# A change to a kernel

A Trainium2 kernel in raw Bass. Each change is traced through the code before it is run; then its result is given, and at the end why.

## The inputs

The reference program's inputs, by name, type and shape:

~~~text
x: float32 [12500, 32]
src: int32 [412500]
dst: int32 [412500]
edge_type_86: int32 [412500]
L0_gnn_attn_w: float32 [64]
L1_gnn_weight: float32 [16, 32, 32]
L1_gnn_w_comp: float32 [86, 16]
L1_gnn_self_loop_weight: float32 [32, 32]
L1_gnn_A1_w: float32 [32, 32]
L1_gnn_A1_b: float32 [32]
L1_gnn_A2_w: float32 [32, 32]
L1_gnn_A2_b: float32 [32]
L1_gnn_rel_emb: float32 [86, 32]
~~~

## The kernel

This version passes the check below. Parts that the changes do not touch are left out, as marked.

~~~python
from contextlib import ExitStack
import concourse.bass as bass
from concourse import mybir
fp32 = mybir.dt.float32
bf16 = mybir.dt.bfloat16
u32 = mybir.dt.uint32
ALU = mybir.AluOpType
ACT = mybir.ActivationFunctionType
AX = mybir.AxisListType
P = 128
N, D, E = 12500, 32, 412500
RELS, BASES = 86, 16
J = 98
NP = P * J
K = 62
GROUPS = 52
T = K * GROUPS
EP = P * T
EB = 512
NEB = EP // EB
SB = 14
SH = SB // 2
# ... lines 23 to 25 left out
KT = T - GROUPS1 * K1
NB = 4
QUADS = GROUPS // NB
F0 = D + 2
W0 = D + 2
R8 = 16
RP = -(-RELS // R8)
SLOTS = RP * R8
# ... lines 34 to 36 left out
STORED = (RP - 1) * W1 + M1 + (RELS - (RP - 1) * R8) * D
CN = 3 * D + SLOTS
CHUNKS = 7
TB = 3
JQ = J // CHUNKS
WC = RELS * D + CN
PB = 512 // D
BIG = 1.0e38
FAR = 4.0e6
SLOPE = 0.01
EPS = 1e-5
assert 2 * (GROUPS - NB + 1) == J and PB == R8 and GROUPS1 % 2 == 0 and 0 < KT < K1
assert E <= EP and T * (P - 1) < E and N <= NP and EP % EB == 0 and J % SB == 0
class Order:
    def __init__(self, engine, sem):
        self.engine, self.sem, self.count = engine, sem, 0
    def done(self, ins):
        ins.then_inc(self.sem, 1)
        self.count += 1
        self.engine.wait_ge(self.sem, self.count)
def build(nc, x, src, dst, etype, attn_w, weight, w_comp, self_w, a1_w, a1_b, a2_w, a2_b, rel_emb, out):
    def dram(name, shape, dt=fp32):
        return nc.dram_tensor(name, shape, dt, kind="Internal").ap()
# ... lines 60 to 65 left out
    feat0_d = dram("layer0_rows", (NP, F0))
# ... lines 67 to 73 left out
    with ExitStack() as ctx:
        def sb(name, shape, dt=fp32):
            return ctx.enter_context(nc.sbuf_tensor(name, shape, dt))
        def sem(name):
            return ctx.enter_context(nc.semaphore(name))
        cont = sb("same_dst_as_before", [P, T])
        xt = sb("x_nodes", [P, J, D])
        h = sb("h_nodes", [P, J, D])
        agg = sb("aggregate_nodes", [P, J, W0])
# ... lines 83 to 96 left out
        ident = sb("identity", [P, P])
# ... lines 98 to 109 left out
        idx = sb("edge_row_index", [P, NB, K], u32)
# ... lines 111 to 113 left out
        cbase_u = sb("chunk_base_u", [P, 1], u32)
        prev, cnt, full, thr, cbase, cedge, y0init, mnew, mcar, e1, e2, cneg = (one[:, i:i + 1] for i in range(12))
        ylast = sb("last_y_hat", [P, D])
        rel_u = sb("slot_u", [P, R8], u32)
        slots = sb("slot", [P, R8])
        rel = sb("relation_of_edge", [P, 2, K1], u32)
        crow = sb("carry_row", [P, 2 * D])
# ... lines 121 to 123 left out
        LOW = 25800
        AW = LOW + T
        arena = sb("arena", [P, AW])
        sdst_e = arena[:, LOW:AW]
        def view(at, shape, dt=None):
            n = 1
            for s in shape:
                n *= s
            assert at + n <= AW
            v = arena[:, at:at + n]
            if dt is not None:
                v = v.bitcast(dt)
                shape = shape[:-1] + [shape[-1] * (2 if dt == bf16 else 1)]
            if len(shape) == 2:
                v = v.rearrange("p (a b) -> p a b", b=shape[1])
            if len(shape) == 3:
                v = v.rearrange("p (a b c) -> p a b c", b=shape[1], c=shape[2])
            return v
        place_at = [0]
        def take(shape, dt=None):
            v = view(place_at[0], shape, dt)
            n = 1
            for size in shape:
                n *= size
            place_at[0] += n
            return v
# ... lines 150 to 155 left out
        sq0 = sdst_e[:, 0:J * D].rearrange("p (j c) -> p j c", c=D)
        rowi = eti
        z0 = view(0, [T])
        place_at[0] = 0
        g0_from_top = view(LOW - NB * K * F0, [NB, K, F0])
        g0 = [g0_from_top[:, NB - 1 - b, :, :] for b in range(NB)]
        feat0 = agg[:, :, :].rearrange("p j c -> p (j c)")[:, 0:J * F0].rearrange("p (j c) -> p j c", c=F0)
        r0 = take([K, W0])
        r0t = take([D + 1, K + 1])
        x0x = take([D + 1, K + 1])
        e0 = take([K])
        el0 = take([K])
        neg0 = take([K])
        tm0 = take([K])
        d0 = take([2 * K])
        ct = take([3 * P])
        cy = take([P])
        cn = take([P])
        cd = take([2 * P])
        cf = take([P])
        tb = view(0, [TB, RP, W1])
        place_at[0] = TB * RP * W1
        hsp = take([J + 1, P], bf16)
        hT = take([TB, P], bf16)
        centered = zeros[:, 0:JQ * D].rearrange("p (j c) -> p j c", c=D)
        squares = zeros[:, JQ * D:2 * JQ * D].rearrange("p (j c) -> p j c", c=D)
        place_at[0] = 0
# ... lines 183 to 195 left out
        ps = ctx.enter_context(nc.psum_tensor("ps", [P, 8, 512], fp32))
        counted = ps[:, 6:8, :].rearrange("p b c -> p (b c)")[:, 0:NEB]
        nidp = ps[:, 7, 512 - J:512]
        by_column = ps[:, 0:7, :].rearrange("p b c -> p (b c)")
        hrow = by_column[:, 0:T].bitcast(u32)
        z0p = by_column[:, 0:T]
        rest = by_column[0:D + 1, 0:WC]
        b0t = ps[:, 0:5, :].rearrange("p b c -> p (b c)")[:, 0:(D + 1) * (K + 1)].rearrange(
            "p (c k) -> p c k", k=K + 1)
        x0b = ps[:, 5, 0:K]
        sdp = ps[:, 6, 0:K]
        neg0p, slope0 = (ps[:, 7, i * K:(i + 1) * K] for i in range(2))
        m0 = ps[:, 7, 2 * K:4 * K + 2].rearrange("p (a k) -> p a k", a=2)
        zp = ps[:, 0:2, :].rearrange("p b c -> p (b c)")[:, 0:D * (K1 + 1)].rearrange("p (c k) -> p c k", k=K1 + 1)
        msp = zp
        zp_tail = ps[:, 0:2, :].rearrange("p b c -> p (b c)")[:, 0:D * (KT + 1)].rearrange(
# ... lines 212 to 221 left out
        s_pool_init = sem("s_pool_init")
# ... lines 223 to 240 left out
        s_sq = sem("s_sq")
# ... lines 242 to 246 left out
        s_feat0 = sem("s_feat0")
        s_feat0_d = sem("s_feat0_d")
# ... lines 249 to 255 left out
        s_idx0 = [sem(f"s_idx0_{i}") for i in range(NB)]
        s_g0 = [sem(f"s_g0_{i}") for i in range(NB)]
        s_g0_free = sem("s_g0_free")
        s_d0 = sem("s_d0")
        s_x0 = sem("s_x0")
        s_sde = sem("s_sde")
        s_sdp = sem("s_sdp")
        s_scan0 = sem("s_scan0")
        s_r0 = sem("s_r0")
        s_r0_d = [sem(f"s_r0_d{i}") for i in range(NB)]
# ... lines 266 to 314 left out
        STEP = 2 * TB
        ready = [0] + list(range(TB + 1, J - 1, STEP)) + [J]
        PARTS = len(ready) - 1
# ... lines 318 to 320 left out
        AHEAD = 2 * JQ
        ZEROED = 16 * (GROUPS + J // 2)
        INDEX, START = 10, 10
# ... lines 324 to 327 left out
        def edges(ap, lo, hi):
            return ap[lo * T:hi * T].rearrange("(p t) -> p t", t=T)
        def nodes(ap, lo, hi):
            return ap[lo * J:hi * J, :].rearrange("(p j) c -> p j c", j=J)
        def flat(ap):
            return ap.rearrange("p c k -> p (c k)")
        def by_edge(ap):
            return ap[:, :, 1:].rearrange("p c k -> p k c")
        def spread(ap, shape):
            return ap.unsqueeze(len(ap.shape)).to_broadcast(shape)
        block = ctx.enter_context(nc.Block())
        @block.sync
        def _(sp):
# ... lines 341 to 348 left out
            def load_edges(tile, ap, landed):
                ap = ap.bitcast(u32)
                for lo, hi in cuts:
                    sp.dma_start(tile[lo:hi, :], edges(ap, lo, hi)).then_inc(landed, 16)
                sp.dma_start(tile[whole:P, 0:e_rest],
                             ap[whole * T:E].rearrange("(p t) -> p t", p=1)).then_inc(landed, 16)
            load_edges(srci, src, s_src_in)
            load_edges(dsti, dst, s_in)
            sp.wait_ge(s_feat0, 1)
            sp.dma_start(feat0_d.rearrange("(p j) c -> p j c", j=J), feat0).then_inc(s_feat0_d, 16)
            load_edges(eti, etype, s_in)
            sp.wait_ge(s_src_in, 4 * 16)
            src_c = src_d.rearrange("(p t) c -> p (t c)", t=T)
            sp.dma_start(src_c, srci).then_inc(s_src_d, 16)
            sp.wait_ge(s_sdst, 1)
            sp.dma_start(sdst_d.rearrange("(p j) c -> p (j c)", j=J), small[:, :]).then_inc(s_sdst_d, 16)
            sp.wait_ge(s_dstf, 1)
            dst_chunks = dst_d.rearrange("(p t) c -> p (t c)", t=T)
            sp.dma_start(dst_chunks, dstf).then_inc(s_dst_d, 16)
            sp.wait_ge(s_dst_d, 16)
            sp.dma_start(prev[1:P, :], dst_chunks[0:P - 1, T - 1:T],
                         allow_slow_non_contiguous=True).then_inc(s_prev, 16)
            sp.dma_start(last_d.rearrange("(k c) -> k c", c=1),
                         dst_d.rearrange("(k e) c -> k (e c)", e=EB)[:, EB - 1:EB],
                         allow_slow_non_contiguous=True).then_inc(s_last_d, 16)
            sp.wait_ge(s_last_d, 16)
            sp.dma_start(samples, last_d.partition_broadcast(P)).then_inc(s_samples, 16)
# ... lines 376 to 398 left out
            sp.dma_start(end_d[1:1 + P].rearrange("(p j) -> p j", j=1), end[:, J - 1:J],
                         allow_slow_non_contiguous=True).then_inc(s_end_d, 16)
            sp.wait_ge(s_end_d, 32)
            sp.dma_start(start[:, 0:1], end_d[0:P].rearrange("(p j) -> p j", j=1),
                         allow_slow_non_contiguous=True).then_inc(s_start, 16)
            row_c = row_d.rearrange("(p t) c -> p (t c)", t=T)
            sp.wait_ge(s_z0_d, 16 * J)
# ... lines 406 to 411 left out
            for to, parts in ((wa, (middle, low, high)), (wb, (low, high, middle))):
                for i, part in enumerate(parts):
                    sp.dma_start(to[(i + 1) * D:(i + 2) * D, :], part[0:D, :]).then_inc(s_wplaced, 16)
            sp.wait_ge(s_src_d, 16)
            z1_h = z1_d.rearrange("(p k t) c -> p k (t c)", p=P, t=K // 2)
            r0_c = r0_d.rearrange("(p t) c -> p t c", t=T)
            def store0(b, g, turn):
                sp.wait_ge(s_r0, g + 1)
                sp.dma_start(r0_c[:, bass.ds(g * K, K), :], r0).then_inc(s_r0_d[b], 16)
                sp.wait_ge(s_r0_d[b], 16 * turn)
                sp.sem_inc(s_r0_free, 1)
                sp.dma_start(z1_h[:, bass.ds(g * 2, 2), :], zeros[:, :].unsqueeze(1).to_broadcast([P, 2, K * D // 2])) \
                    .then_inc(s_zero1_d, 16)
            t_j = table_d.rearrange("(p j r) c -> p j (r c)", j=J, r=RP)
            def clear_unused(g):
                sp.dma_start(t_j[:, bass.ds(g * 2, 2), STORED:RP * W1],
                             zeros[:, 0:RP * W1 - STORED].unsqueeze(1).to_broadcast([P, 2, RP * W1 - STORED])) \
                    .then_inc(s_zero1_d, 16)
            for it in range(0, QUADS - 1):
                for b in range(NB):
                    store0(b, NB * it + b, it + 1)
                    clear_unused(NB * it + b)
                    sp.dma_start(idx[:, b, :], src_c[:, bass.ds((NB * it + b + NB) * K, K)]).then_inc(s_idx0[b], 16)
            for b in range(NB):
                store0(b, GROUPS - NB + b, QUADS)
                if b == 0:
                    clear_unused(GROUPS - NB)
            for b in range(2):
                sp.wait_ge(s_g0[b], 16 * K * QUADS)
                sp.dma_start(idx[:, b, 0:K1], row_c[:, b * K1:(b + 1) * K1]).then_inc(s_idx1[b], 16)
            def store_table(b, n):
                sp.wait_ge(s_ev_act, 6 * n + 12)
                sp.wait_ge(s_ev_dve, 3 * n + 6)
                sp.dma_start(t_j[:, bass.ds(n, 1), 0:STORED].rearrange("p a c -> p (a c)"),
                             tb[:, b, :, :].rearrange("p r c -> p (r c)")[:, 0:STORED]).then_inc(s_tb[b], 16)
# ... lines 447 to 461 left out
            def load1(at, k=K1):
                sp.dma_start(z1[:, 0:k, :], z1_c[:, bass.ds(at, k), :]).then_inc(s_z1, 16)
            def load_rel(b, at, k=K1):
                sp.dma_start(rel[:, b, 0:k], rel_c[:, bass.ds(at, k)]).then_inc(s_rel[b], 16)
            def store1(b, g, turn, k=K1):
                sp.wait_ge(s_r1, g + 1)
                sp.dma_start(r1_c[:, bass.ds(g * K1, k), :], r1[:, 0:k, :]).then_inc(s_r1_d[b], 16)
                sp.wait_ge(s_r1_d[b], 16 * turn)
                sp.sem_inc(s_r1_free, 1)
# ... lines 471 to 506 left out
            sp.wait_ge(s_zero1_d, ZEROED)
            sp.wait_ge(s_feat0_d, 16)
            sp.wait_ge(s_sdst_d, 16)
            sp.wait_ge(s_yhat_d, 16)
            sp.wait_ge(s_cfix_d, 32)
        @block.gpsimd
        def _(pool):
            def gather(tile, table, index, done):
                pool.indirect_dma_start(tile, None, table, bass.IndirectOffsetOnAxis(ap=index, axis=0)) \
                    .then_inc(done, 16)
            pool.iota(nid_u[:, :], [[1, J]], base=0, channel_multiplier=J).then_inc(s_pool_init, 1)
            pool.iota(cbase_u[:, :], [[0, 1]], base=0, channel_multiplier=T).then_inc(s_pool_init, 1)
            pool.iota(rel_u[:, :], [[1, R8]], base=0, channel_multiplier=0).then_inc(s_pool_init, 1)
            pool.memset(ident[:, :], 0.0).then_inc(s_pool_init, 1)
            pool.wait_ge(s_pool_init, 4)
            pool.affine_select(out=ident[:, :], in_=ident[:, :], compare_op=ALU.not_equal, fill=1.0,
                               base=0, pattern=[[-1, P]], channel_multiplier=1).then_inc(s_pool_init, 1)
            pool.wait_ge(s_feat0_d, 16)
            def first0(b, lo=0, hi=K):
                pool.wait_ge(s_idx_first, 1)
                for k in range(lo, hi):
                    gather(g0[b][:, k, :], feat0_d, idx[:, b, k:k + 1], s_g0[b])
# ... lines 529 to 543 left out
            def score_at_start(j):
                pool.indirect_dma_start(z0_d, bass.IndirectOffsetOnAxis(ap=scat[:, j:j + 1], axis=0),
                                        small[:, j:j + 1], None, bounds_check=EP - 1, oob_is_err=False) \
                    .then_inc(s_z0_d, 16)
# ... lines 548 to 554 left out
            for it in range(1, QUADS):
                for b in range(NB):
                    pool.wait_ge(s_idx0[b], 16 * it)
                    pool.wait_ge(s_g0_free, NB * it + b - 1)
                    pool.nop(nofuse=True)
                    for k in range(K):
                        gather(g0[b][:, k, :], feat0_d, idx[:, b, k:k + 1], s_g0[b])
            def fix(rows, width, all_stored, groups, turn):
                pool.wait_ge(all_stored, groups + 1)
                gather(crow[:, 0:width], rows, cedge_u[:, 0:1], s_crow)
                pool.wait_ge(s_cfix, turn)
                pool.indirect_dma_start(rows, bass.IndirectOffsetOnAxis(ap=cedge_u[:, 0:1], axis=0),
                                        cfix[:, 0:width], None).then_inc(s_cfix_d, 16)
                pool.wait_ge(s_cfix_d, 16 * turn)
            fix(r0_d, W0, s_r0_free, GROUPS, 1)
# ... lines 570 to 603 left out
        def _(act):
            for i, at in enumerate(halves):
                act.wait_ge(s_centered, i + 1)
                act.activation(sq0[:, at, :], feat0[:, at, 0:D], ACT.Square).then_inc(s_sq, 1)
            for i, at in enumerate(halves):
                act.wait_ge(s_var, i + 1)
                act.activation(rstd[:, at], small[:, at], ACT.Sqrt).then_inc(s_std, 1)
            act.wait_ge(s_in, 8 * 16)
            act.activation(dstf, dsti, ACT.Copy).then_inc(s_dstf, 1)
            act.wait_ge(s_pool_init, 5)
            act.activation(identb[:, :], ident[:, :], ACT.Copy).then_inc(s_identb, 1)
            act.wait_ge(s_wps, 1)
            per = 5
            for q in range(0, D, per):
                n = min(per, D - q)
                act.activation(wall[0:D, 0:RELS * D].rearrange("i (r o) -> i o r", o=D)[:, q:q + n, :],
                               ps[0:D, q // per, 0:n * RELS].rearrange("i (o r) -> i o r", r=RELS),
                               ACT.Copy).then_inc(s_wrel, 1)
            act.activation(wall[:, RELS * D + 3 * D:RELS * D + 3 * D + RELS], ps[0:D + 1, 6, 2 * RELS:3 * RELS], ACT.Copy).then_inc(s_wrel, 1)
            act.wait_ge(s_wrel, 8)
            act.wait_ge(s_w, 160)
            act.activation(rest, wall[:, :], ACT.Copy).then_inc(s_wrel, 1)
            act.wait_ge(s_wparts, 1)
            act.wait_ge(s_z0, 16)
            act.activation(z0p, z0, ACT.Copy).then_inc(s_z0p, 1)
            act.wait_ge(s_sde, 1)
            act.activation(sdp, sdst_e[:, 0:K], ACT.Copy).then_inc(s_sdp, 1)
            def soft0(g, u, more):
                b = u % 2
                act.wait_ge(s_d0, g + 1)
                act.activation(x0b, d0[:, K:2 * K], ACT.Exp)
                act.activation(x0x[:, :, 1:K + 1], d0[:, 0:K].unsqueeze(1).to_broadcast([P, D + 1, K]), ACT.Exp) \
                    .then_inc(s_x0, 1)
                if more:
                    act.activation(sdp, sdst_e[:, bass.ds((g + 1) * K, K)], ACT.Copy).then_inc(s_sdp, 1)
                act.wait_ge(s_r0_free, g + 1)
                act.activation(r0[:, :, D + 1], m0[:, b, 1:K + 1], ACT.Copy)
                act.wait_ge(s_scan0, g + 1)
                act.activation(r0[:, :, 0:D + 1], by_edge(r0t), ACT.Copy).then_inc(s_r0, 1)
            for it in range(0, QUADS - 1):
                for u in range(NB):
                    soft0(NB * it + u, u, True)
            for u in range(NB):
                soft0(GROUPS - NB + u, u, u < NB - 1)
            act.wait_ge(s_cd, 1)
            act.activation(cd[0:D + 1, :], cd[0:D + 1, :], ACT.Exp).then_inc(s_cx, 1)
            act.wait_ge(s_ce, 1)
            act.activation(one[:, 9:11], one[:, 9:11], ACT.Exp).then_inc(s_cex, 1)
            def root(c):
                at = slice(ready[c], ready[c + 1])
                act.wait_ge(s_sqrt_in, 1 + c)
                act.activation(rstd[:, at], small[:, at], ACT.Sqrt).then_inc(s_sqrt, 1)
            root(0)
            act.sem_inc(s_ev_act, 6)
            def take_transposed(b):
                act.activation(hT[:, b, :], ps[:, 7, 0:2 * P], ACT.Copy).then_inc(s_hT, 1)
            act.wait_ge(s_tp, 1)
            take_transposed(0)
            def slot(n, b):
# ... lines 663 to 666 left out
                for q in (0, 2, 4):
                    act.wait_ge(s_pbank, 6 * n + q + 1)
                    act.activation(tb[:, b, q, M1:W1], ps[:, q, :], ACT.Copy).then_inc(s_ev_act, 1)
                act.wait_ge(s_pnode, n + 2)
                act.activation(tb[:, b, :, X1:M1], ps[:, 6, 0:2 * D].unsqueeze(1).to_broadcast([P, RP, 2 * D]),
                               ACT.Copy).then_inc(s_ev_act, 1)
                act.activation(tb[:, b, :, 0:X1], ps[:, 6, 3 * D:CN].rearrange("p (r a) -> p r a", a=R8),
                               ACT.Copy).then_inc(s_ev_act, 1)
                act.activation(yhat[:, bass.ds(n, 1), :].rearrange("p a c -> p (a c)"), ps[:, 6, 2 * D:3 * D],
                               ACT.Copy).then_inc(s_ev_act, 1)
            for c in range(PARTS):
                if c == 1:
# ... lines 679 to 687 left out
            def relation(b, turn, k=K1):
                act.wait_ge(s_rel[b], 16 * turn)
                act.activation(relp[b][:, 0:k], rel[:, b, 0:k], ACT.Copy)
            def y_starts(g, k=K1, same=contx, y=zp):
                act.activation(same[:, :, 1:], cont[:, bass.ds(g * K1, k)].unsqueeze(1).to_broadcast([P, D, k]),
                               ACT.Copy)
                act.activation(y[:, :, 0], ylast[:, :], ACT.Copy)
                act.wait_ge(s_z1, 16 * (g + 1))
                act.activation(by_edge(y), z1[:, 0:k, :], ACT.Copy).then_inc(s_zp, 1)
            def edges1(g, b, turn, k=K1, scanned=r1t, k_next=K1, same=contx, y=zp):
                act.wait_ge(s_lg, g + 1)
                act.activation(th[:, 0:k], lg[:, 0:k], ACT.Tanh, scale=float(D) ** -0.5).then_inc(s_th, 1)
                act.wait_ge(s_r1_free, g + 1)
                act.activation(r1[:, 0:k, D:2 * D], g1[:, b, 0:k, X1 + D:M1], ACT.Copy).then_inc(s_self, 1)
                if turn is not None:
                    relation(1 - b, turn, k_next)
                act.wait_ge(s_scan1, g + 1)
                if turn is not None:
                    y_starts(g + 1, k_next, same, y)
                act.activation(r1[:, 0:k, 0:D], by_edge(scanned), ACT.Copy).then_inc(s_r1, 1)
            act.wait_ge(s_yl, 1)
            relation(0, 1)
# ... lines 710 to 717 left out
        def _(pe):
            pe.wait_ge(s_w, 160)
            pe.wait_ge(s_kblk, 1)
            bas = basis.rearrange("b (i o) -> b i o", o=D)
            for q in range(D):
                nc.tensor.matmul(ps[0:D, q // 5, q % 5 * RELS:(q % 5 + 1) * RELS], bas[:, :, q], comp_t[:, :],
                                 start=True, stop=True)
            nc.tensor.matmul(ps[0:D + 1, 6, 2 * RELS:3 * RELS], a1b[:, :], rel_t[:, :], start=True, stop=True) \
                .then_inc(s_wps, 1)
            pe.wait_ge(s_pool_init, 5)
            pe.wait_ge(s_wrel, 8)
            pe.wait_ge(s_cin, 1)
            for i in range(3):
                ins = nc.tensor.transpose(ps[0:D + 1, 0, i * P:(i + 1) * P], cin[:, i, :], ident[:, :])
            ins.then_inc(s_ct, 1)
            pe.wait_ge(s_cback, 1)
            nc.tensor.transpose(ps[:, 1, 0:D + 1], cn[0:D + 1, :], ident[0:D + 1, 0:D + 1])
            nc.tensor.transpose(ps[:, 1, D + 1:2 * D + 2], cy[0:D + 1, :], ident[0:D + 1, 0:D + 1]) \
                .then_inc(s_cb, 1)
            pe.wait_ge(s_h1, 1)
            pe.wait_ge(s_identb, 1)
            pe.wait_ge(s_wplaced, 9 * 16)
            def transpose_slot(n):
                parts = hsp[:, bass.ds(n, 1), :].rearrange("p a c -> p (a c)")
                for i in range(2):
                    ins = nc.tensor.matmul(ps[:, 7, i * P:(i + 1) * P], parts[:, i * P:(i + 1) * P], identb[:, :],
                                           start=True, stop=True)
                ins.then_inc(s_tp, 1)
            transpose_slot(0)
            pe.nop(nofuse=True).then_inc(s_pnode, 1)
            def slot(n, b):
                pe.wait_ge(s_hT, n + 1)
                pe.nop(nofuse=True)
                transpose_slot(n + 1)
                for q in range(6):
                    if q % 2 == 0:
                        pe.wait_ge(s_ev_act, 6 * n + q // 2 + 1)
                    else:
                        pe.wait_ge(s_ev_dve, 3 * n + q // 2 + 1)
                    wide = min(PB, RELS - q * PB) * D
                    at = slice(q * 512, q * 512 + wide)
                    nc.tensor.matmul(ps[:, q, 0:wide], hT[:, b, 0:P], wa[:, at], start=True, stop=False)
                    nc.tensor.matmul(ps[:, q, 0:wide], hT[:, b, P:2 * P], wb[:, at], start=False, stop=True) \
                        .then_inc(s_pbank, 1)
                pe.wait_ge(s_ev_act, 6 * n + 6)
                at = slice(RELS * D, WC)
                nc.tensor.matmul(ps[:, 6, 0:CN], hT[:, b, 0:P], wa[:, at], start=True, stop=False)
# ... lines 765 to 767 left out
            for c in range(PARTS):
                pe.wait_ge(s_h1, c + 1)
                count = cols[c + 1] - cols[c]
                for it in range(0, count // TB):
                    for u in range(TB):
                        slot(cols[c] + TB * it + u, u)
                for u in range(count % TB):
                    slot(cols[c] + count // TB * TB + u, u)
            pe.wait_ge(s_cin, 2)
            for i in range(2):
                ins = nc.tensor.transpose(ps[0:D, 0, i * P:(i + 1) * P], cin[:, i, 0:D], ident[:, :])
            ins.then_inc(s_ct, 1)
            pe.wait_ge(s_cback, 2)
            nc.tensor.transpose(ps[:, 1, 0:D], cn1[0:D, :], ident[0:D, 0:D]).then_inc(s_cb, 1)
        @block.vector
        def _(v):
# ... lines 784 to 793 left out
            v.memset(wall[:, RELS * D + 3 * D + RELS:WC], 0.0)
            v.memset(wall[D:D + 1, RELS * D + D:RELS * D + 2 * D], 0.0)
            v.memset(wall[D:D + 1, 0:RELS * D], 0.0).then_inc(s_set, 1)
            v.memset(feat0[:, :, D:D + 1], 1.0)
            v.wait_ge(s_pool_init, 3)
            v.tensor_copy(slots[:, :], rel_u[:, :])
            v.tensor_copy(nid[:, :], nid_u[:, :])
            done(v.tensor_copy(cbase, cbase_u[:, :]))
            roots = [0]
            def layer_norm(at, count, xc, sq, to):
                sm, wide = small[:, at], [P, count, D]
                done(v.tensor_reduce(sm, xt[:, at, :], AX.X, ALU.add))
                done(v.tensor_scalar(sm, sm, -1.0 / D, None, ALU.mult))
                done(v.tensor_tensor(xc, xt[:, at, :], spread(sm, wide), ALU.add))
                done(v.tensor_tensor(sq, xc, xc, ALU.mult))
                done(v.tensor_reduce(sm, sq, AX.X, ALU.add))
                v.tensor_scalar(sm, sm, 1.0 / D, EPS, ALU.mult, ALU.add).then_inc(s_sqrt_in, 1)
                roots[0] += 1
                v.wait_ge(s_sqrt, roots[0])
                done(v.reciprocal(sm, rstd[:, at]))
                return v.scalar_tensor_tensor(out=to, in0=xc, scalar=0.0, in1=spread(sm, wide), op0=ALU.max,
                                              op1=ALU.mult)
            v.wait_ge(s_x, 5 * 16)
            h0 = feat0[:, :, 0:D]
            for at in halves:
                done(v.tensor_reduce(small[:, at], xt[:, at, :], AX.X, ALU.add))
                done(v.tensor_scalar(small[:, at], small[:, at], -1.0 / D, None, ALU.mult))
                v.tensor_tensor(h0[:, at, :], xt[:, at, :], spread(small[:, at], [P, J // 2, D]), ALU.add) \
                    .then_inc(s_centered, 1)
            for i, at in enumerate(halves):
                v.wait_ge(s_sq, i + 1)
                done(v.tensor_reduce(small[:, at], sq0[:, at, :], AX.X, ALU.add))
                v.tensor_scalar(small[:, at], small[:, at], 1.0 / D, EPS, ALU.mult, ALU.add).then_inc(s_var, 1)
# ... lines 827 to 831 left out
            v.wait_ge(s_src_in, 4 * 16)
            v.tensor_copy(idx[:, :, :].rearrange("p b k -> p (b k)"), srci[:, 0:NB * K]).then_inc(s_idx_first, 1)
            def weighted(half):
                w = wattn[:, half * D:(half + 1) * D].unsqueeze(1).to_broadcast([P, J, D])
                done(v.tensor_tensor(sq0, h0, w, ALU.mult))
            weighted(0)
            v.tensor_reduce(feat0[:, :, D + 1], sq0, AX.X, ALU.add).then_inc(s_feat0, 1)
            v.wait_ge(s_feat0, 1)
            weighted(1)
            v.tensor_reduce(small[:, :], sq0, AX.X, ALU.add).then_inc(s_sdst, 1)
            v.wait_ge(s_sdst, 1)
            v.wait_ge(s_in, 8 * 16)
# ... lines 844 to 876 left out
            def starts(at):
                done(v.tensor_tensor(nonempty[:, at], start[:, at], end[:, at], ALU.is_lt))
                done(v.tensor_scalar(kcnt[:, at], nonempty[:, at], -FAR, FAR, ALU.mult, ALU.add))
                v.tensor_tensor(scat[:, at], start[:, at], kcnt[:, at], ALU.add).then_inc(s_nodeidx, 1)
# ... lines 881 to 895 left out
            v.wait_ge(s_nodeidx, 2)
            v.tensor_tensor_scan(sdst_e[:, 0:T], cont[:, :], z0p, y0init, ALU.mult, ALU.add).then_inc(s_sde, 1)
            v.wait_ge(s_sde, 1)
            v.memset(m0[:, 1, K:K + 1], -BIG).then_inc(s_g0_free, 2)
            v.memset(x0x[:, :, 0:1], 0.0)
            v.memset(r0t[:, :, K:K + 1], 0.0).then_inc(s_r0_free, 1)
            v.wait_ge(s_r0_free, 1)
            for it in range(0, QUADS):
                for u in range(NB):
                    g, b = NB * it + u, u % 2
                    at = bass.ds(g * K, K)
                    done(v.tensor_scalar(neg0p, cont[:, at], BIG, -BIG, ALU.mult, ALU.add))
                    v.tensor_copy(neg0, neg0p)
                    v.tensor_copy(b0t[:, :, 0], r0t[:, :, K])
                    v.wait_ge(s_sdp, g + 1)
                    v.wait_ge(s_g0[u], 16 * K * (it + 1))
                    done(v.tensor_tensor(e0, g0[u][:, :, D + 1], sdp, ALU.add))
                    done(v.tensor_scalar(slope0, e0, SLOPE, None, ALU.mult))
                    done(v.tensor_tensor(el0, slope0, e0, ALU.max))
                    v.tensor_copy(m0[:, b, 0:1], m0[:, 1 - b, K:K + 1])
                    done(v.tensor_tensor_scan(m0[:, b, 1:K + 1], neg0p, el0, m0[:, 1 - b, K:K + 1], ALU.add, ALU.max))
                    v.tensor_tensor(d0[:, K:2 * K], el0, m0[:, b, 1:K + 1], ALU.subtract)
                    done(v.tensor_tensor(tm0, m0[:, b, 0:K], neg0, ALU.add))
                    v.tensor_tensor(d0[:, 0:K], tm0, m0[:, b, 1:K + 1], ALU.subtract).then_inc(s_d0, 1)
                    v.wait_ge(s_x0, g + 1)
                    v.tensor_tensor(by_edge(b0t), g0[u][:, :, 0:D + 1], spread(x0b, [P, K, D + 1]), ALU.mult) \
                        .then_inc(s_g0_free, 1)
                    v.wait_ge(s_g0_free, g + 3)
                    v.tensor_tensor_scan(flat(r0t), flat(x0x), flat(b0t), 0.0, ALU.mult, ALU.add).then_inc(s_scan0, 1)
                    v.wait_ge(s_scan0, g + 1)
                    v.wait_ge(s_r0, g + 1)
            F, C = D + 1, P - 1
            v.tensor_copy(cin[:, 0, :], r0t[:, :, K])
            v.tensor_copy(cin[:, 1, :], m0[:, 1, K:K + 1].to_broadcast([P, F]))
            v.tensor_scalar(cin[:, 2, :], thr.to_broadcast([P, F]), BIG, -BIG, ALU.mult, ALU.add).then_inc(s_cin, 1)
            v.tensor_scalar(cneg, cont[:, 0:1], BIG, -BIG, ALU.mult, ALU.add)
            v.memset(cd[0:F, :], 0.0)
# ... lines 933 to 939 left out
            v.tensor_tensor(cd[0:F, 0:C], cf[0:F, 0:C], cy[0:F, 1:P], ALU.subtract)
            v.tensor_tensor(cd[0:F, P:P + C], maxs, cy[0:F, 1:P], ALU.subtract).then_inc(s_cd, 1)
            v.wait_ge(s_cx, 1)
            done(v.tensor_tensor(cf[0:F, 0:C], sums, cd[0:F, P:P + C], ALU.mult))
# ... lines 944 to 950 left out
            v.tensor_tensor(e1, crow[:, F:F + 1], mnew, ALU.subtract)
            v.tensor_tensor(e2, mcar, mnew, ALU.subtract).then_inc(s_ce, 1)
            v.wait_ge(s_cex, 1)
            done(v.tensor_scalar(crow[:, 0:F], crow[:, 0:F], e1, None, ALU.mult))
# ... lines 955 to 970 left out
                def place(first, copies, part):
                    return v.tensor_copy(blocks8[:, :, first:first + copies, :],
                                         part.unsqueeze(2).to_broadcast([P, count, copies, D]))
# ... lines 974 to 982 left out
            def slot(n, b):
                v.wait_ge(s_tb_free, n + 1)
                for q in (1, 3, 5):
                    wide = min(PB, RELS - q * PB) * D
                    v.wait_ge(s_pbank, 6 * n + q + 1)
                    v.tensor_copy(tb[:, b, q, M1:M1 + wide], ps[:, q, 0:wide]).then_inc(s_ev_dve, 1)
# ... lines 989 to 1061 left out
INPUTS = ["x", "src", "dst", "edge_type_86", "L0_gnn_attn_w", "L1_gnn_weight", "L1_gnn_w_comp",
          "L1_gnn_self_loop_weight", "L1_gnn_A1_w", "L1_gnn_A1_b", "L1_gnn_A2_w", "L1_gnn_A2_b", "L1_gnn_rel_emb"]
def kernel(**inputs):
# ... lines 1065 to 1069 left out
    for name in INPUTS:
        a = np.ascontiguousarray(inputs[name])
        arrays[f"in_{name}"] = a
        args.append(nc.dram_tensor(f"in_{name}", a.shape, mybir.dt.from_np(a.dtype), kind="ExternalInput").ap())
    args.append(nc.dram_tensor("out_0", (N, D), fp32, kind="ExternalOutput").ap())
# ... lines 1075 to 1078 left out
~~~

## The check

Each version is built for the chip and then run in the instruction-level simulator with its race detector on. The run must end, and the outputs must be finite and agree with the reference within bounds. A version can fail by a data race, a semaphore race, a deadlock, NaN or inf, wrong values, a read of memory that it has not written, or a refusal by the build. The simulator fills memory that was never written with NaN and refuses most reads of bytes that still belong to an earlier tile.

## Change 1, to the kernel above

~~~diff
--- before.py
+++ after.py
@@ -3,6 +3,7 @@
 from concourse import mybir
 fp32 = mybir.dt.float32
 bf16 = mybir.dt.bfloat16
+fp16 = mybir.dt.float16
 u32 = mybir.dt.uint32
 ALU = mybir.AluOpType
 ACT = mybir.ActivationFunctionType
@@ -26,7 +27,7 @@
 KT = T - GROUPS1 * K1
 NB = 4
 QUADS = GROUPS // NB
-F0 = D + 2
+F0 = D + 1
 W0 = D + 2
 R8 = 16
 RP = -(-RELS // R8)
@@ -44,8 +45,17 @@
 BIG = 1.0e38
 FAR = 4.0e6
 SLOPE = 0.01
+S0, H0 = 0, 1
+PC, BATCH, PARTS0 = 12, 4, 3
+PERG = PC // BATCH
+KP = K - PC
+LOWS, HIGHS, TALL = 8, 13, 2
+FP = D + 1
+COLS0 = (GROUPS - NB) * PC
+TW = HIGHS * FP + 1
 EPS = 1e-5
 assert 2 * (GROUPS - NB + 1) == J and PB == R8 and GROUPS1 % 2 == 0 and 0 < KT < K1
+assert J == LOWS * (HIGHS - 1) + TALL and PC % BATCH == 0 and HIGHS <= R8
 assert E <= EP and T * (P - 1) < E and N <= NP and EP % EB == 0 and J % SB == 0
 class Order:
     def __init__(self, engine, sem):
@@ -114,6 +124,12 @@
         cbase_u = sb("chunk_base_u", [P, 1], u32)
         prev, cnt, full, thr, cbase, cedge, y0init, mnew, mcar, e1, e2, cneg = (one[:, i:i + 1] for i in range(12))
         ylast = sb("last_y_hat", [P, D])
+        code_u = sb("code_u", [P, PC], u32)
+        high_u = sb("high_u", [P, PC], u32)
+        code = sb("code", [P, PC], fp16)
+        identh = sb("identity_h", [P, P], fp16)
+        lowid_u = sb("low_id_u", [P, LOWS], u32)
+        lowid = sb("low_id", [P, LOWS])
         rel_u = sb("slot_u", [P, R8], u32)
         slots = sb("slot", [P, R8])
         rel = sb("relation_of_edge", [P, 2, K1], u32)
@@ -168,11 +184,22 @@
         neg0 = take([K])
         tm0 = take([K])
         d0 = take([2 * K])
+        m0 = take([2, K + 1])
         ct = take([3 * P])
         cy = take([P])
         cn = take([P])
         cd = take([2 * P])
         cf = take([P])
+        onehot = [take([LOWS, BATCH * P // 2], bf16) for _ in range(2)]
+        tparts = [take([LOWS, TW // 2], bf16) for _ in range(2)]
+        assert place_at[0] <= LOW - NB * K * F0
+        spare0 = h[:, :, :].rearrange("p j c -> p (j c)")
+        tparts.append(spare0[:, 0:LOWS * TW // 2].bitcast(bf16).rearrange("p (a b) -> p a b", a=LOWS))
+        spare0 = spare0[:, LOWS * TW // 2:]
+        picked = [spare0[:, i * HIGHS * FP:(i + 1) * HIGHS * FP].rearrange("p (a c) -> p a c", c=FP) for i in range(2)]
+        spare0 = spare0[:, 2 * HIGHS * FP:]
+        high0 = [spare0[:, i * PC * HIGHS:(i + 1) * PC * HIGHS].rearrange("p (k a) -> p k a", a=HIGHS) for i in range(2)]
+        tab = agg[:, :, :].rearrange("p j c -> p (j c)")[:, 0:J * F0].rearrange("p (j c) -> p j c", c=F0)
         tb = view(0, [TB, RP, W1])
         place_at[0] = TB * RP * W1
         hsp = take([J + 1, P], bf16)
@@ -200,12 +227,13 @@
         hrow = by_column[:, 0:T].bitcast(u32)
         z0p = by_column[:, 0:T]
         rest = by_column[0:D + 1, 0:WC]
-        b0t = ps[:, 0:5, :].rearrange("p b c -> p (b c)")[:, 0:(D + 1) * (K + 1)].rearrange(
-            "p (c k) -> p c k", k=K + 1)
-        x0b = ps[:, 5, 0:K]
-        sdp = ps[:, 6, 0:K]
-        neg0p, slope0 = (ps[:, 7, i * K:(i + 1) * K] for i in range(2))
-        m0 = ps[:, 7, 2 * K:4 * K + 2].rearrange("p (a k) -> p a k", a=2)
+        b0t = by_column[:, 0:D * (K + 1)].rearrange("p (c k) -> p c k", k=K + 1)
+        assert D * (K + 1) <= 4 * 512
+        codes = ps[:, 4, 0:BATCH * P]
+        neg0p, slope0 = (ps[:, 5, i * K:(i + 1) * K] for i in range(2))
+        sum0 = ps[:, 5, 2 * K:3 * K + 1]
+        x0b = sum0[:, 1:]
+        found = [ps[:, 6 + i, 0:HIGHS * FP] for i in range(2)]
         zp = ps[:, 0:2, :].rearrange("p b c -> p (b c)")[:, 0:D * (K1 + 1)].rearrange("p (c k) -> p c k", k=K1 + 1)
         msp = zp
         zp_tail = ps[:, 0:2, :].rearrange("p b c -> p (b c)")[:, 0:D * (KT + 1)].rearrange(
@@ -256,10 +284,16 @@
         s_idx0 = [sem(f"s_idx0_{i}") for i in range(NB)]
         s_g0 = [sem(f"s_g0_{i}") for i in range(NB)]
         s_g0_free = sem("s_g0_free")
+        s_tab = sem("s_tab")
+        s_parts0 = sem("s_parts0")
+        s_code = sem("s_code")
+        s_codes = sem("s_codes")
+        s_onehot = sem("s_onehot")
+        s_found = sem("s_found")
+        s_picked = sem("s_picked")
         s_d0 = sem("s_d0")
         s_x0 = sem("s_x0")
         s_sde = sem("s_sde")
-        s_sdp = sem("s_sdp")
         s_scan0 = sem("s_scan0")
         s_r0 = sem("s_r0")
         s_r0_d = [sem(f"s_r0_d{i}") for i in range(NB)]
@@ -362,6 +396,8 @@
             sp.dma_start(src_c, srci).then_inc(s_src_d, 16)
             sp.wait_ge(s_sdst, 1)
             sp.dma_start(sdst_d.rearrange("(p j) c -> p (j c)", j=J), small[:, :]).then_inc(s_sdst_d, 16)
+            sp.wait_ge(s_feat0_d, 16)
+            sp.dma_start(tab, feat0_d.rearrange("(a p) c -> p a c", p=P)).then_inc(s_tab, 16)
             sp.wait_ge(s_dstf, 1)
             dst_chunks = dst_d.rearrange("(p t) c -> p (t c)", t=T)
             sp.dma_start(dst_chunks, dstf).then_inc(s_dst_d, 16)
@@ -417,6 +453,8 @@
             r0_c = r0_d.rearrange("(p t) c -> p t c", t=T)
             def store0(b, g, turn):
                 sp.wait_ge(s_r0, g + 1)
+                if g + NB < GROUPS:
+                    sp.dma_start(idx[:, b, :], src_c[:, bass.ds((g + NB) * K, K)]).then_inc(s_idx0[b], 16)
                 sp.dma_start(r0_c[:, bass.ds(g * K, K), :], r0).then_inc(s_r0_d[b], 16)
                 sp.wait_ge(s_r0_d[b], 16 * turn)
                 sp.sem_inc(s_r0_free, 1)
@@ -431,13 +469,12 @@
                 for b in range(NB):
                     store0(b, NB * it + b, it + 1)
                     clear_unused(NB * it + b)
-                    sp.dma_start(idx[:, b, :], src_c[:, bass.ds((NB * it + b + NB) * K, K)]).then_inc(s_idx0[b], 16)
             for b in range(NB):
                 store0(b, GROUPS - NB + b, QUADS)
                 if b == 0:
                     clear_unused(GROUPS - NB)
             for b in range(2):
-                sp.wait_ge(s_g0[b], 16 * K * QUADS)
+                sp.wait_ge(s_g0[b], 16 * (K + KP * (QUADS - 1)))
                 sp.dma_start(idx[:, b, 0:K1], row_c[:, b * K1:(b + 1) * K1]).then_inc(s_idx1[b], 16)
             def store_table(b, n):
                 sp.wait_ge(s_ev_act, 6 * n + 12)
@@ -517,8 +554,9 @@
             pool.iota(nid_u[:, :], [[1, J]], base=0, channel_multiplier=J).then_inc(s_pool_init, 1)
             pool.iota(cbase_u[:, :], [[0, 1]], base=0, channel_multiplier=T).then_inc(s_pool_init, 1)
             pool.iota(rel_u[:, :], [[1, R8]], base=0, channel_multiplier=0).then_inc(s_pool_init, 1)
+            pool.iota(lowid_u[:, :], [[P, LOWS]], base=0, channel_multiplier=1).then_inc(s_pool_init, 1)
             pool.memset(ident[:, :], 0.0).then_inc(s_pool_init, 1)
-            pool.wait_ge(s_pool_init, 4)
+            pool.wait_ge(s_pool_init, 5)
             pool.affine_select(out=ident[:, :], in_=ident[:, :], compare_op=ALU.not_equal, fill=1.0,
                                base=0, pattern=[[-1, P]], channel_multiplier=1).then_inc(s_pool_init, 1)
             pool.wait_ge(s_feat0_d, 16)
@@ -557,7 +595,7 @@
                     pool.wait_ge(s_idx0[b], 16 * it)
                     pool.wait_ge(s_g0_free, NB * it + b - 1)
                     pool.nop(nofuse=True)
-                    for k in range(K):
+                    for k in range(KP):
                         gather(g0[b][:, k, :], feat0_d, idx[:, b, k:k + 1], s_g0[b])
             def fix(rows, width, all_stored, groups, turn):
                 pool.wait_ge(all_stored, groups + 1)
@@ -604,13 +642,13 @@
         def _(act):
             for i, at in enumerate(halves):
                 act.wait_ge(s_centered, i + 1)
-                act.activation(sq0[:, at, :], feat0[:, at, 0:D], ACT.Square).then_inc(s_sq, 1)
+                act.activation(sq0[:, at, :], feat0[:, at, H0:H0 + D], ACT.Square).then_inc(s_sq, 1)
             for i, at in enumerate(halves):
                 act.wait_ge(s_var, i + 1)
                 act.activation(rstd[:, at], small[:, at], ACT.Sqrt).then_inc(s_std, 1)
             act.wait_ge(s_in, 8 * 16)
             act.activation(dstf, dsti, ACT.Copy).then_inc(s_dstf, 1)
-            act.wait_ge(s_pool_init, 5)
+            act.wait_ge(s_pool_init, 6)
             act.activation(identb[:, :], ident[:, :], ACT.Copy).then_inc(s_identb, 1)
             act.wait_ge(s_wps, 1)
             per = 5
@@ -626,25 +664,21 @@
             act.wait_ge(s_wparts, 1)
             act.wait_ge(s_z0, 16)
             act.activation(z0p, z0, ACT.Copy).then_inc(s_z0p, 1)
-            act.wait_ge(s_sde, 1)
-            act.activation(sdp, sdst_e[:, 0:K], ACT.Copy).then_inc(s_sdp, 1)
-            def soft0(g, u, more):
+            def soft0(g, u):
                 b = u % 2
                 act.wait_ge(s_d0, g + 1)
                 act.activation(x0b, d0[:, K:2 * K], ACT.Exp)
                 act.activation(x0x[:, :, 1:K + 1], d0[:, 0:K].unsqueeze(1).to_broadcast([P, D + 1, K]), ACT.Exp) \
                     .then_inc(s_x0, 1)
-                if more:
-                    act.activation(sdp, sdst_e[:, bass.ds((g + 1) * K, K)], ACT.Copy).then_inc(s_sdp, 1)
                 act.wait_ge(s_r0_free, g + 1)
                 act.activation(r0[:, :, D + 1], m0[:, b, 1:K + 1], ACT.Copy)
                 act.wait_ge(s_scan0, g + 1)
                 act.activation(r0[:, :, 0:D + 1], by_edge(r0t), ACT.Copy).then_inc(s_r0, 1)
             for it in range(0, QUADS - 1):
                 for u in range(NB):
-                    soft0(NB * it + u, u, True)
+                    soft0(NB * it + u, u)
             for u in range(NB):
-                soft0(GROUPS - NB + u, u, u < NB - 1)
+                soft0(GROUPS - NB + u, u)
             act.wait_ge(s_cd, 1)
             act.activation(cd[0:D + 1, :], cd[0:D + 1, :], ACT.Exp).then_inc(s_cx, 1)
             act.wait_ge(s_ce, 1)
@@ -724,8 +758,35 @@
                                  start=True, stop=True)
             nc.tensor.matmul(ps[0:D + 1, 6, 2 * RELS:3 * RELS], a1b[:, :], rel_t[:, :], start=True, stop=True) \
                 .then_inc(s_wps, 1)
-            pe.wait_ge(s_pool_init, 5)
+            pe.wait_ge(s_pool_init, 6)
+            def spell(n):
+                g, q = NB + n // PERG, n % PERG
+                pe.wait_ge(s_code, g - NB + 1)
+                for c in range(BATCH):
+                    at = q * BATCH + c
+                    ins = nc.tensor.matmul(codes[:, c * P:(c + 1) * P], code[:, at:at + 1].to_broadcast([P, P]),
+                                           identh[:, :], start=True, stop=True)
+                ins.then_inc(s_codes, 1)
+            def find(col):
+                n, c = col // BATCH, col % BATCH
+                if col >= 2:
+                    pe.wait_ge(s_picked, col - 1)
+                for a in range(LOWS):
+                    wide = (HIGHS if a < TALL else HIGHS - 1) * FP
+                    for i in range(PARTS0):
+                        ins = nc.tensor.matmul(found[col % 2][:, 0:wide], onehot[n % 2][:, a, c * P:(c + 1) * P],
+                                               tparts[i][:, a, 0:wide], start=a == 0 and i == 0,
+                                               stop=a == LOWS - 1 and i == PARTS0 - 1)
+                ins.then_inc(s_found, 1)
             pe.wait_ge(s_wrel, 8)
+            pe.wait_ge(s_parts0, 1)
+            spell(0)
+            for n in range(COLS0 // BATCH):
+                pe.wait_ge(s_onehot, n + 1)
+                if n + 1 < COLS0 // BATCH:
+                    spell(n + 1)
+                for c in range(BATCH):
+                    find(n * BATCH + c)
             pe.wait_ge(s_cin, 1)
             for i in range(3):
                 ins = nc.tensor.transpose(ps[0:D + 1, 0, i * P:(i + 1) * P], cin[:, i, :], ident[:, :])
@@ -794,10 +855,10 @@
             v.memset(wall[:, RELS * D + 3 * D + RELS:WC], 0.0)
             v.memset(wall[D:D + 1, RELS * D + D:RELS * D + 2 * D], 0.0)
             v.memset(wall[D:D + 1, 0:RELS * D], 0.0).then_inc(s_set, 1)
-            v.memset(feat0[:, :, D:D + 1], 1.0)
-            v.wait_ge(s_pool_init, 3)
+            v.wait_ge(s_pool_init, 4)
             v.tensor_copy(slots[:, :], rel_u[:, :])
             v.tensor_copy(nid[:, :], nid_u[:, :])
+            v.tensor_copy(lowid[:, :], lowid_u[:, :])
             done(v.tensor_copy(cbase, cbase_u[:, :]))
             roots = [0]
             def layer_norm(at, count, xc, sq, to):
@@ -814,7 +875,7 @@
                 return v.scalar_tensor_tensor(out=to, in0=xc, scalar=0.0, in1=spread(sm, wide), op0=ALU.max,
                                               op1=ALU.mult)
             v.wait_ge(s_x, 5 * 16)
-            h0 = feat0[:, :, 0:D]
+            h0 = feat0[:, :, H0:H0 + D]
             for at in halves:
                 done(v.tensor_reduce(small[:, at], xt[:, at, :], AX.X, ALU.add))
                 done(v.tensor_scalar(small[:, at], small[:, at], -1.0 / D, None, ALU.mult))
@@ -835,7 +896,7 @@
                 w = wattn[:, half * D:(half + 1) * D].unsqueeze(1).to_broadcast([P, J, D])
                 done(v.tensor_tensor(sq0, h0, w, ALU.mult))
             weighted(0)
-            v.tensor_reduce(feat0[:, :, D + 1], sq0, AX.X, ALU.add).then_inc(s_feat0, 1)
+            v.tensor_reduce(feat0[:, :, S0], sq0, AX.X, ALU.add).then_inc(s_feat0, 1)
             v.wait_ge(s_feat0, 1)
             weighted(1)
             v.tensor_reduce(small[:, :], sq0, AX.X, ALU.add).then_inc(s_sdst, 1)
@@ -900,30 +961,95 @@
             v.memset(x0x[:, :, 0:1], 0.0)
             v.memset(r0t[:, :, K:K + 1], 0.0).then_inc(s_r0_free, 1)
             v.wait_ge(s_r0_free, 1)
-            for it in range(0, QUADS):
-                for u in range(NB):
-                    g, b = NB * it + u, u % 2
-                    at = bass.ds(g * K, K)
-                    done(v.tensor_scalar(neg0p, cont[:, at], BIG, -BIG, ALU.mult, ALU.add))
-                    v.tensor_copy(neg0, neg0p)
-                    v.tensor_copy(b0t[:, :, 0], r0t[:, :, K])
-                    v.wait_ge(s_sdp, g + 1)
-                    v.wait_ge(s_g0[u], 16 * K * (it + 1))
-                    done(v.tensor_tensor(e0, g0[u][:, :, D + 1], sdp, ALU.add))
-                    done(v.tensor_scalar(slope0, e0, SLOPE, None, ALU.mult))
-                    done(v.tensor_tensor(el0, slope0, e0, ALU.max))
-                    v.tensor_copy(m0[:, b, 0:1], m0[:, 1 - b, K:K + 1])
-                    done(v.tensor_tensor_scan(m0[:, b, 1:K + 1], neg0p, el0, m0[:, 1 - b, K:K + 1], ALU.add, ALU.max))
-                    v.tensor_tensor(d0[:, K:2 * K], el0, m0[:, b, 1:K + 1], ALU.subtract)
-                    done(v.tensor_tensor(tm0, m0[:, b, 0:K], neg0, ALU.add))
-                    v.tensor_tensor(d0[:, 0:K], tm0, m0[:, b, 1:K + 1], ALU.subtract).then_inc(s_d0, 1)
-                    v.wait_ge(s_x0, g + 1)
-                    v.tensor_tensor(by_edge(b0t), g0[u][:, :, 0:D + 1], spread(x0b, [P, K, D + 1]), ALU.mult) \
-                        .then_inc(s_g0_free, 1)
-                    v.wait_ge(s_g0_free, g + 3)
-                    v.tensor_tensor_scan(flat(r0t), flat(x0x), flat(b0t), 0.0, ALU.mult, ALU.add).then_inc(s_scan0, 1)
-                    v.wait_ge(s_scan0, g + 1)
-                    v.wait_ge(s_r0, g + 1)
+            def landed0(g):
+                return 16 * (K + KP * (g // NB))
+            def scores0(g):
+                u, b, at = g % NB, g % 2, bass.ds(g * K, K)
+                done(v.tensor_scalar(neg0p, cont[:, at], BIG, -BIG, ALU.mult, ALU.add))
+                v.tensor_copy(neg0, neg0p)
+                v.tensor_copy(b0t[:, :, 0], r0t[:, 0:D, K])
+                v.tensor_copy(sum0[:, 0:1], r0t[:, D, K:K + 1])
+                v.wait_ge(s_g0[u], landed0(g))
+                done(v.tensor_tensor(e0, g0[u][:, :, S0], sdst_e[:, at], ALU.add))
+                done(v.tensor_scalar(slope0, e0, SLOPE, None, ALU.mult))
+                done(v.tensor_tensor(el0, slope0, e0, ALU.max))
+                v.tensor_copy(m0[:, b, 0:1], m0[:, 1 - b, K:K + 1])
+                done(v.tensor_tensor_scan(m0[:, b, 1:K + 1], neg0p, el0, m0[:, 1 - b, K:K + 1], ALU.add, ALU.max))
+                v.tensor_tensor(d0[:, K:2 * K], el0, m0[:, b, 1:K + 1], ALU.subtract)
+                done(v.tensor_tensor(tm0, m0[:, b, 0:K], neg0, ALU.add))
+                v.tensor_tensor(d0[:, 0:K], tm0, m0[:, b, 1:K + 1], ALU.subtract).then_inc(s_d0, 1)
+            def weigh0(g):
+                v.wait_ge(s_x0, g + 1)
+                v.tensor_tensor(by_edge(b0t), g0[g % NB][:, :, H0:H0 + D], spread(x0b, [P, K, D]), ALU.mult) \
+                    .then_inc(s_g0_free, 1)
+                v.wait_ge(s_g0_free, g + 3)
+            def scan0(g):
+                if g > 0:
+                    v.wait_ge(s_r0, g)
+                v.tensor_tensor_scan(r0t[:, D, :], x0x[:, D, :], sum0, 0.0, ALU.mult, ALU.add)
+                v.tensor_tensor_scan(flat(r0t[:, 0:D, :]), flat(x0x[:, 0:D, :]), flat(b0t), 0.0, ALU.mult, ALU.add) \
+                    .then_inc(s_scan0, 1)
+                v.wait_ge(s_scan0, g + 1)
+            def take_codes(g):
+                v.wait_ge(s_idx0[g % NB], 16 * (g // NB))
+                of = idx[:, g % NB, KP:K]
+                done(v.tensor_scalar(code_u[:, :], of, LOWS * P - 1, None, ALU.bitwise_and))
+                v.tensor_copy(code[:, :], code_u[:, :]).then_inc(s_code, 1)
+                done(v.tensor_scalar(high_u[:, :], of, 10, None, ALU.logical_shift_right))
+                done(v.tensor_tensor(high0[g % 2], spread(high_u[:, :], [P, PC, HIGHS]),
+                                     slots[:, 0:HIGHS].unsqueeze(1).to_broadcast([P, PC, HIGHS]), ALU.is_equal))
+            def mark(n, lows):
+                v.wait_ge(s_codes, n + 1)
+                for a in lows:
+                    ins = v.tensor_scalar(onehot[n % 2][:, a, :], codes, lowid[:, a:a + 1], None, ALU.is_equal)
+                if lows[-1] == LOWS - 1:
+                    ins.then_inc(s_onehot, 1)
+            def pick(g, i):
+                col = (g - NB) * PC + i
+                wide = [P, HIGHS, FP]
+                v.wait_ge(s_found, col + 1)
+                v.tensor_tensor(picked[col % 2], found[col % 2].rearrange("p (a c) -> p a c", c=FP),
+                                spread(high0[g % 2][:, i, :], wide), ALU.mult).then_inc(s_picked, 1)
+                v.wait_ge(s_picked, col + 1)
+                done(v.tensor_reduce(g0[g % NB][:, KP + i, 0:FP], picked[col % 2].rearrange("p a c -> p c a"),
+                                     AX.X, ALU.add))
+            scores0(0)
+            weigh0(0)
+            scan0(0)
+            v.wait_ge(s_tab, 16)
+            wide, tall = slice(0, LOWS * (HIGHS - 1)), slice(LOWS * (HIGHS - 1), J)
+            tab_wide = tab[:, wide, 0:FP].rearrange("p (b a) c -> p a b c", a=LOWS)
+            tab_tall = tab[:, tall, 0:FP]
+            for i in range(PARTS0):
+                of = tparts[i][:, :, 0:HIGHS * FP].rearrange("p a (b c) -> p a b c", c=FP)
+                of_wide, of_tall = of[:, :, 0:HIGHS - 1, :], of[:, 0:TALL, HIGHS - 1, :]
+                v.tensor_copy(of_wide, tab_wide)
+                done(v.tensor_copy(of_tall, tab_tall))
+                if i < PARTS0 - 1:
+                    v.tensor_tensor(tab_wide, tab_wide, of_wide, ALU.subtract)
+                    done(v.tensor_tensor(tab_tall, tab_tall, of_tall, ALU.subtract))
+            v.tensor_copy(identh[:, :], ident[:, :]).then_inc(s_parts0, 1)
+            take_codes(NB)
+            mark(0, range(LOWS))
+            per = LOWS // BATCH
+            for g in range(1, GROUPS):
+                to = g + NB - 1
+                more = to < GROUPS
+                scores0(g)
+                for i in range(PC if more else 0):
+                    n, c = (to - NB) * PERG + i // BATCH, i % BATCH
+                    if i == PC - BATCH and to + 1 < GROUPS:
+                        take_codes(to + 1)
+                    if n + 1 < COLS0 // BATCH:
+                        mark(n + 1, range(c * per, (c + 1) * per))
+                    pick(to, i)
+                    if i == 0:
+                        weigh0(g)
+                    if i == 1:
+                        scan0(g)
+                if not more:
+                    weigh0(g)
+                    scan0(g)
             F, C = D + 1, P - 1
             v.tensor_copy(cin[:, 0, :], r0t[:, :, K])
             v.tensor_copy(cin[:, 1, :], m0[:, 1, K:K + 1].to_broadcast([P, F]))
~~~

### Trace

1. Hunks in diff order.
- Constants: `fp16`; `F0` 34 to 33; score in column 0, features in 1..32; `PC=12`, `KP=50`, `FP=33`, `COLS0=576`, `TW=430`.
- SBUF: `code_u`, `high_u`, `code`, `identh`, `lowid_u`, `lowid`.
- Arena: `m0` moves in from PSUM; two `onehot` and two `tparts` are added. The third part, `picked` and `high0` lie in `h`; `tab` lies in `agg`.
- PSUM: `b0t` banks 0-3, `codes` bank 4, `neg0p`/`slope0`/`sum0` bank 5, `found` banks 6 and 7.
- Semaphores: seven new, `s_sdp` gone.
- SP: loads `tab`; the `idx` reload moves ahead of the row store; the `s_g0` total changes.
- Pool: one more iota; later groups gather 50 columns.
- ACT: the `sdp` copies go.
- PE: `spell` and `find`.
- DVE: the loop is split into `scores0`, `weigh0`, `scan0`, `take_codes`, `mark`, `pick`.

2. Space. The arena takes are `r0` 2108, `r0t` and `x0x` 2079 each, four of 62, `d0` 124, `m0` 126, then 384+128+128+256+128, ending at 7788. Two `onehot` of 8*256 end at 11884; two `tparts` of 8*215 end at 15324. The assert limit is 25800-4*62*33 = 17616. In `h`, 3136 words hold 1720+858+312 = 2890. New tensors cost about 440 bytes per partition.

3. PSUM shapes. `b0t` is 32*63 = 2016 of 2048 words. `codes` is 512, one bank. Bank 5 uses 124+63 words. Each `found` is 429 words. Every matmul output stays in one bank.

4. Is the lookup right? `lowid[p,a]` = 128a+p from `pattern=[[P, LOWS]]`. `spell` has lhsT[k,m]=code[k] and an identity rhs, so each output row holds code[n] at column n. `tab` puts node 128A+p at [p,A]; with A=8b+a, node & 1023 = 128a+p and node >> 10 = b. `tab_wide` views A<96 as "(b a)"; A=96,97 go to a=0,1, b=12. That matches. Codes up to 1023 are exact in fp16. The one-hot is zero or one, and three bf16 parts with two subtractions carry about 24 bits.

5. Does the narrow `find` leave columns stale? a=0 starts with width 429 and i=0 only, so the bank bits clear once; a=1 is 429 wide and a>=2 is 396. Columns 396..428 receive exactly their two lows. The stop falls on a 396-wide matmul, but last_mm has no observable effect on the chip, as the Trainium skill's PSUM page says.

6. Is the denominator kept? The ones column is gone. `x0b = sum0[:, 1:]` holds the weights and `sum0[:, 0:1]` takes `r0t[:, D, K:K + 1]`. The separate scan uses `x0x[:, D, :]`, whose first element is memset to 0, so the state starts from the carry. `r0` keeps features, sum, maximum in the old order.

7. ACT against DVE in bank 5. ACT writes `x0b` after `s_d0` reaches g+1. Until `v.wait_ge(s_x0, g + 1)` DVE runs only `mark` (bank 4), `pick` (bank 6) and perhaps SBUF work. `sum0` is read in `scan0`, and the next `s_d0` comes after `s_scan0` is awaited. No overlap.

8. The removed `v.wait_ge(s_r0, g + 1)`. ACT reads `r0t` for g while DVE runs `scores0(g+1)`, which only reads `r0t`. The overwrite in `scan0(g+1)` first waits `s_r0` >= g+1. `m0[b]` is rewritten by `scores0(g+2)`, after that same wait. `d0` is rewritten only after `s_x0`. At the end, g=51, DVE only reads `r0t` and `m0` for `cin`. The removed `s_sde`/`sdp` waits on ACT leave `soft0` behind `s_d0`, and DVE itself waited for `s_sde` before reading `sdst_e`.

9. Code and index handshakes. `take_codes(4)` waits `s_idx0[0]` >= 16; SP issues that in `store0(0)` once `s_r0` is 1, which `scan0(0)` enables. Trip g=1: to=4. At i=0 `mark(1)` needs `s_codes` 2; PE passes `s_onehot` 1 and spells 1 before finding. At i=8 `take_codes(5)` waits `s_idx0[1]` >= 16, sent once `s_r0` is 2; `scan0(1)` ran at i=1. PE in batch n=2 waits `s_code` 2 in `spell(3)` before `find(8)`; DVE supplies it before `pick(4, 8)`. No cycle. Middle, g=24: to=27, `take_codes(28)` waits `s_idx0[0]` >= 112; the load comes from `store0(24)`, the seventh on slot 0. Last, g=48: to=51, n ends at 143, and `spell(144)` and `mark(144)` are both guarded.

10. Buffer reuse. `code` is rewritten at i=8, after `mark` of the group's third batch waited for its `s_codes`. `codes` is rewritten after `s_onehot`. `onehot[(n+1)%2]` is rewritten only after all picks of batch n-1, each past `s_found`. `find(col)` waits `s_picked` >= col-1, which is the pick of col-2. `high0` alternates by group. By these waits PE and DVE stay in different banks at any one time.

11. `g0`. `pick(g+3)` writes slot (g-1)%4, whose `weigh0(g-1)` is complete. Pool waits 4it+b-1, equal to the value after that slot's `weigh0`. Gathers write columns 0..49, DVE writes 50..61. `landed0` gives 992 for the first quad, then 800 more each; the last is 16*(62+600), the same as SP's. The moved `idx` reload for g+4 follows `s_r0` g+1, hence follows all reads of that slot.

12. `tab` over `agg`. The DMA follows `s_sdst` (last `weighted`) and `s_feat0_d` 16 (store landed). DVE waits `s_tab` 16. `ident` for `identh`: DVE waited only 4 on `s_pool_init`, but `s_x0` comes from ACT after its wait for 6, so the order holds transitively. `lowid_u` is the fourth increment, covered by the wait for 4.

13. Padding rows of `feat0_d` now enter matmuls against zeros, so a NaN there would spread. The pad fill of `xt` is in left-out lines; layer norm already read all of `xt`. Other arena users (`eti`, `dstf`) and other users of `agg` and `h` are also left out, so their overlap with `onehot`, `tparts` or `tab` cannot be judged here.

14. Operand rules. `e0` has two SBUF inputs, both starting at partition 0. `picked`, `by_edge(b0t)` and the scans have one PSUM input each. The bitwise operations read and write u32. DVE writes to PSUM are fp32. PE pairs are fp16 with fp16 and bf16 with bf16.

15. Weighing: no printed line fails. The riskiest access is PE reading `onehot` and writing `found` beside DVE; `pe.wait_ge(s_onehot, n + 1)`, `v.wait_ge(s_found, col + 1)` and `pe.wait_ge(s_picked, col - 1)` close it. The remaining risk is the hidden overlays. The forecast is a pass.

Verdict before the run: it passes the check (chance of passing: 77 in 100).

### Result

The version passed the check. It also gave the right result on a Trainium2 chip.

## Why change 1 passed

A near version failed with a data race:

~~~text
PsumBankConflict: PSUM bank conflict (core 0): DVE WRITE(ps) and the earlier Activation WRITE(ps) both use PSUM bank 4, partitions 0-31, and nothing orders them: the earlier instruction is Activation instruction #17 and engine DVE is only synchronized with Activation instructions through #16.
Prior Instruction I-22049 : ACT Activation wait:S[s_sde]>=1 out=[dt.float32@ps_set+2141:[[4096, 128], [1, 62]]] in=[dt.float32@arena_set+25800:[[29024, 128], [1, 62]], 0, 1, 0] func=ActivationFunctionType.Copy  update:S[s_sdp]++1
Current Instruction I-43770 : DVE Memset out=[dt.float32@ps_set+2452:[[4096, 128], [1, 1]]] mode=Const constant=4271273625  update:S[s_g0_free]+=2
~~~

From that version to this one (the hunks that bear on the fault; 6 others are left out):

~~~diff
--- before.py
+++ after.py
@@ -185,4 +185,5 @@
         tm0 = take([K])
         d0 = take([2 * K])
+        m0 = take([2, K + 1])
         ct = take([3 * P])
         cy = take([P])
@@ -227,10 +228,10 @@
         z0p = by_column[:, 0:T]
         rest = by_column[0:D + 1, 0:WC]
-        b0t = ps[:, 0:5, :].rearrange("p b c -> p (b c)")[:, 0:(D + 1) * (K + 1)].rearrange(
-            "p (c k) -> p c k", k=K + 1)
-        B4 = (D + 1) * (K + 1) - 4 * 512
-        x0b, sdp, neg0p, slope0 = (ps[:, 4, B4 + i * K:B4 + (i + 1) * K] for i in range(4))
-        m0 = ps[:, 4, B4 + 4 * K:B4 + 6 * K + 2].rearrange("p (a k) -> p a k", a=2)
-        codes = ps[:, 5, 0:BATCH * P]
+        b0t = by_column[:, 0:D * (K + 1)].rearrange("p (c k) -> p c k", k=K + 1)
+        assert D * (K + 1) <= 4 * 512
+        codes = ps[:, 4, 0:BATCH * P]
+        neg0p, slope0 = (ps[:, 5, i * K:(i + 1) * K] for i in range(2))
+        sum0 = ps[:, 5, 2 * K:3 * K + 1]
+        x0b = sum0[:, 1:]
         found = [ps[:, 6 + i, 0:HIGHS * FP] for i in range(2)]
         zp = ps[:, 0:2, :].rearrange("p b c -> p (b c)")[:, 0:D * (K1 + 1)].rearrange("p (c k) -> p c k", k=K1 + 1)
@@ -665,7 +665,5 @@
             act.wait_ge(s_z0, 16)
             act.activation(z0p, z0, ACT.Copy).then_inc(s_z0p, 1)
-            act.wait_ge(s_sde, 1)
-            act.activation(sdp, sdst_e[:, 0:K], ACT.Copy).then_inc(s_sdp, 1)
-            def soft0(g, u, more):
+            def soft0(g, u):
                 b = u % 2
                 act.wait_ge(s_d0, g + 1)
@@ -673,6 +671,4 @@
                 act.activation(x0x[:, :, 1:K + 1], d0[:, 0:K].unsqueeze(1).to_broadcast([P, D + 1, K]), ACT.Exp) \
                     .then_inc(s_x0, 1)
-                if more:
-                    act.activation(sdp, sdst_e[:, bass.ds((g + 1) * K, K)], ACT.Copy).then_inc(s_sdp, 1)
                 act.wait_ge(s_r0_free, g + 1)
                 act.activation(r0[:, :, D + 1], m0[:, b, 1:K + 1], ACT.Copy)
@@ -973,8 +968,8 @@
                 done(v.tensor_scalar(neg0p, cont[:, at], BIG, -BIG, ALU.mult, ALU.add))
                 v.tensor_copy(neg0, neg0p)
-                v.tensor_copy(b0t[:, :, 0], r0t[:, :, K])
-                v.wait_ge(s_sdp, g + 1)
+                v.tensor_copy(b0t[:, :, 0], r0t[:, 0:D, K])
+                v.tensor_copy(sum0[:, 0:1], r0t[:, D, K:K + 1])
                 v.wait_ge(s_g0[u], landed0(g))
-                done(v.tensor_tensor(e0, g0[u][:, :, S0], sdp, ALU.add))
+                done(v.tensor_tensor(e0, g0[u][:, :, S0], sdst_e[:, at], ALU.add))
                 done(v.tensor_scalar(slope0, e0, SLOPE, None, ALU.mult))
                 done(v.tensor_tensor(el0, slope0, e0, ALU.max))
~~~

The easiest place to break was the start of the layer-0 loop, where ACT and DVE both woke on `s_sde` in the kernel before the change and in the near version. In the near version `sdp` and `m0` shared bank 4: `B4` is 31, so `sdp` starts at 2048+31+62 = 2141 and `m0[:, 1, K:K + 1]` at 2327+63+62 = 2452, the two offsets in the message. ACT's first `sdp` copy (I-22049) and DVE's `v.memset(m0[:, 1, K:K + 1], -BIG)` (I-43770) each needed only `s_sde`. DVE's first wait on `s_sdp` came later.

The kernel before the change had the same two instructions, but `sdp` lay in bank 6 and `m0` in bank 7. Here `m0 = take([2, K + 1])` puts `m0` in SBUF, and the `sdp` copies are gone: `e0` reads `sdst_e[:, at]`.

What remains for ACT in PSUM during the loop is `x0b` in bank 5. DVE uses that bank before it raises `s_d0` and again after `v.wait_ge(s_x0, g + 1)`; in between it touches only banks 4 and 6. The deciding rule, from the message and the Trainium skill's PSUM page, is that two engines need an order per bank × quadrant even at different addresses.

The trace in hindsight. The forecast was right. Step 7 decided it: ACT's `x0b` write lies between `s_d0` and `s_x0`, while DVE stays out of bank 5. Step 8 covers the removed `sdp` copies but does not mention the start, where ACT and DVE both woke on `s_sde`. The recounts hold: 7788, 15324 and 17616 words; 2890 of 3136; 440 bytes; 112 for `s_idx0[0]`; 992 and then 800 for `s_g0`. Step 13 rested on left-out lines; the result settles its doubts about padding NaN and hidden overlays of `agg`, `h` and the arena for the inputs run.

To carry over. When small PSUM scratch tensors are packed into one bank to free others, list every PE, ACT and DVE access per bank, first-trip initialisers included, and find the wait that orders each pair from two engines; two engines released by the same semaphore are not ordered with each other.
